# A change to a kernel

A Trainium2 kernel in Tile. Each change is traced through the code before it is run; then its result is given, and at the end why.

## The inputs

From the reference program:

~~~python
kernel_name = 'mk_decoder_postln_d1_seqx_r4_461b4e'
~~~

The reference program's inputs, by name, type and shape:

~~~text
x: float32 [8, 256, 256]
ctx_1024: float32 [8, 256, 256]
L0_attn_diff: float32 [4, 256, 256]
L0_attn_h_in_proj_w: float32 [1024, 256]
L0_attn_h_conv_w: float32 [512, 4]
L0_attn_h_conv_b: float32 [512]
L0_attn_h_x_proj_w: float32 [48, 512]
L0_attn_h_dt_proj_w: float32 [512, 16]
L0_attn_h_dt_proj_b: float32 [512]
L0_attn_h_A_log: float32 [512, 16]
L0_attn_h_D_param: float32 [512]
L0_attn_h_out_proj_w: float32 [256, 512]
L0_attn_d_in_proj_w: float32 [1024, 256]
L0_attn_d_conv_w: float32 [512, 4]
L0_attn_d_conv_b: float32 [512]
L0_attn_d_x_proj_w: float32 [48, 512]
L0_attn_d_dt_proj_w: float32 [512, 16]
L0_attn_d_dt_proj_b: float32 [512]
L0_attn_d_A_log: float32 [512, 16]
L0_attn_d_D_param: float32 [512]
L0_attn_d_out_proj_w: float32 [256, 512]
L0_xattn_Wq: float32 [256, 256]
L0_xattn_bq: float32 [256]
L0_xattn_Wk: float32 [256, 256]
L0_xattn_bk: float32 [256]
L0_xattn_Wv: float32 [256, 256]
L0_xattn_bv: float32 [256]
L0_xattn_Wo: float32 [256, 256]
L0_xattn_bo: float32 [256]
L0_xattn_W1: float32 [256, 1024]
L0_xattn_b1: float32 [1024]
L0_xattn_W2: float32 [1024, 256]
L0_xattn_b2: float32 [256]
L0_xattn_ln1_g: float32 [256]
L0_xattn_ln1_b: float32 [256]
L0_xattn_ln2_g: float32 [256]
L0_xattn_ln2_b: float32 [256]
L0_ffn_router_w: float32 [160, 256]
L0_ffn_expert_bias: float32 [160]
L0_ffn_w_gate: float32 [160, 128, 256]
L0_ffn_w_down: float32 [160, 256, 128]
L0_ffn_w_gate_shared: float32 [128, 256]
L0_ffn_w_down_shared: float32 [256, 128]
~~~

## The kernel

This version passes the check below. Parts that the changes do not touch are left out, as marked.

~~~python
from contextlib import ExitStack
import concourse.bass as bass
import concourse.tile as tile
from concourse import mybir
from concourse.bass_types import dram_disjoint_views
from concourse.masks import make_identity
from concourse._compat import with_exitstack
F32 = mybir.dt.float32
AF = mybir.ActivationFunctionType
ALU = mybir.AluOpType
AX = mybir.AxisListType
P = 128
B, S, D = 8, 256, 256
KD = D // P
TT = S // P
DI = 512
KI = DI // P
NS = 16
RK = 16
NTAP = 4
FF = 1024
KF = FF // P
NE = 160
TOPK = 8
ROUTED_SCALE = 2.5
EPS = 1e-5
NG = 4
LEAD = 3
# ... lines 29 to 39 stand in the diff
C_DTB = C_CONVB + KI
C_D = C_DTB + KI
C_ALOG = C_D + KI
C_BQ = C_ALOG + KI * NS
# ... lines 44 to 52 left out
def decoder_layer(
# ... lines 54 to 70 left out
    shared: bass.AP,
    out: bass.AP,
):
    nc = tc.nc
# ... lines 75 to 80 stand in the diff
    make_identity(nc, ident)
    eps = keep.tile([P, 1], F32, name="eps")
# ... lines 83 to 105 stand in the diff
    nc.vector.memset(ones, 1.0)
    before_me = keep.tile([P, P], F32, name="before_me")
    nc.gpsimd.affine_select(
        out=before_me, in_=ones, pattern=[[1, P]], compare_op=ALU.is_gt, fill=0.0, base=0, channel_multiplier=-1
# ... lines 110 to 117 stand in the diff
        rs = small.tile([P, TT], F32, tag="rs", name=f"rs_{name}")
        nm = small.tile([P, TT], F32, tag="nm", name=f"nm_{name}")
        nb = small.tile([P, TT], F32, tag="nb", name=f"nb_{name}")
        for c in range(TT):
# ... lines 122 to 127 stand in the diff
        for c in range(TT):
            nc.scalar.activation(nb[:, c : c + 1], nm[:, c : c + 1], AF.Identity, scale=rs[:, c : c + 1])
        return rs, nb
    def layernorm(dst, src, name):
        rs, nb = scaling(src, name)
        for c in range(TT):
            nc.scalar.activation(
                dst[:, c, :], src[:, c, :], AF.Identity, bias=nb[:, c : c + 1], scale=rs[:, c : c + 1]
            )
    def turned(src, name):
        pt = bank(f"pt_{name}").rearrange("p (k t) -> p k t", k=KD)
        for k in range(KD):
            for c in range(TT):
                nc.tensor.transpose(pt[:, k, c * P : (c + 1) * P], src[:, c, k * P : (k + 1) * P], ident)
        return pt
    def mid(row, n):
# ... lines 144 to 159 stand in the diff
            return t
        def load_x(b):
            xt = m2.tile([P, KD, S], F32, tag="xt", name=f"xt_{b}")
# ... lines 163 to 177 left out
        rt_sb = weight(router, KD, NE, "rt_sb")
        none = wts.tile([P, D], F32, name="none")
        nc.gpsimd.memset(none, BIG)
# ... lines 181 to 193 stand in the diff
        diag = wts.tile([P, KI, P], F32, name="diag")
        for k in range(KI):
            nc.vector.tensor_scalar_mul(diag[:, k, :], ident, cv[:, C_D + k : C_D + k + 1])
# ... lines 197 to 201 left out
        def head(b, xt, made):
            u = m1.tile([P, KI, S], F32, tag="u", name=f"u_{b}")
            sz = m2.tile([P, KI, S], F32, tag="sz", name=f"sz_{b}")
# ... lines 205 to 213 left out
            for j in range(KI // 2):
                pj = projected(j)
                yield
                for e in range(2):
                    k = 2 * j + e
                    nc.scalar.activation(
                        u[:, k, :], pj[:, e, :], AF.Identity, bias=cv[:, C_CONVB + k : C_CONVB + k + 1],
                        scale=cv[:, C_CONVW + (k + 1) * NTAP - 1 : C_CONVW + (k + 1) * NTAP],
# ... lines 222 to 231 left out
                    if e == 0:
                        yield
            for j in range(KI // 2):
# ... lines 235 to 243 stand in the diff
            yield
            xd = m2.tile([RK + 2 * NS, S], F32, tag="xd", name=f"xd_{b}")
            nc.scalar.copy(xd, px[: RK + 2 * NS, :S])
# ... lines 247 to 263 left out
            nc.scalar.activation(e, v, AF.Abs)
            yield
            nc.scalar.activation(e, e, AF.Exp, scale=-1.0)
# ... lines 267 to 275 stand in the diff
            nc.vector.scalar_tensor_tensor(delta, v, 0.0, delta, ALU.max, ALU.add)
            du = m2.tile([P, KI, S], F32, tag="du", name=f"du_{b}")
            nc.gpsimd.tensor_mul(du, delta, u)
# ... lines 279 to 289 left out
        def decays(b, n, made):
            for k in range(KI):
                nc.scalar.activation(
                    decay[k // 2][:, k % 2, 1:], made["delta"][:, k, 1:], AF.Exp,
                    scale=na[:, k * NS + n : k * NS + n + 1],
                )
        def scans(b, n, made):
            gf = made.pop(n)
            for j in range(KI // 2):
                part = slice(j * NT, (j + 1) * NT)
# ... lines 300 to 302 left out
        def output(b, n, made):
# ... lines 304 to 308 left out
            if n == 0:
                made["ya"] = [acc.tile([P, NT], F32, tag="acc", name=f"ya_{b}_{j}") for j in range(KI // 2)]
# ... lines 311 to 319 left out
        def rest(b, sz, ya):
# ... lines 321 to 367 left out
            pt = turned(x1, f"x1_{b}")
# ... lines 369 to 371 left out
            pq = projected(wq, x1t, "qt")
# ... lines 373 to 384 left out
            yield
            yield
            scale = 1.0 / 16.0
# ... lines 388 to 393 stand in the diff
                nc.scalar.activation(
                    prob[:, c, :], psc[:, c, :], AF.Exp, bias=top[:, c : c + 1], scale=scale,
                    accum_out=total[:, c : c + 1],
# ... lines 397 to 399 left out
            pt = turned(prob, f"prob_{b}")
# ... lines 401 to 411 left out
            at = a1.tile([P, KD, S], F32, tag="x1t", name=f"at_{b}")
# ... lines 413 to 431 left out
            for k in range(KD):
                nc.scalar.activation(
                    x2t[:, k, :], pt[:, k, :], AF.Identity, bias=cv[:, C_H1 + k : C_H1 + k + 1],
                    scale=cv[:, C_G1 + k : C_G1 + k + 1],
# ... lines 436 to 438 left out
            ht = a1.tile([P, KF, S], F32, tag="ht", name=f"ht_{b}")
            for j in range(KF // 2):
                ph = bank(f"ph_{b}_{j}").rearrange("p (e t) -> p e t", e=2)
# ... lines 442 to 464 left out
            nc.gpsimd.tensor_add(x2, x2, x1)
            yield
            yield
# ... lines 468 to 473 stand in the diff
            yield
            xt = x3_t[:, :, b * S : (b + 1) * S]
            nc.scalar.copy(xt, pt)
            pl = bank(f"pl_{b}")[:, : TT * NE].rearrange("p (c e) -> p c e", c=TT)
            for c in range(TT):
                for k in range(KD):
                    nc.tensor.matmul(
                        pl[:, c, :], xt[:, k, c * P : (c + 1) * P], rt_sb[:, k, :], start=(k == 0), stop=(k == KD - 1)
                    )
# ... lines 483 to 490 stand in the diff
            best = small.tile([P, TT, TOPK], F32, tag="best", name=f"best_{b}")
            which = small.tile([P, TT, TOPK], mybir.dt.uint32, tag="which", name=f"which_{b}")
            whichf = small.tile([P, TT, TOPK], F32, tag="whichf", name=f"whichf_{b}")
            den = small.tile([P, TT], F32, tag="den", name=f"den_{b}")
# ... lines 495 to 504 left out
            pn = bank(f"pn_{b}")
            for c in range(TT):
                at = pn[:, c * NE : (c + 1) * NE]
                nc.tensor.matmul(at, before_me, chosen[:, c, :], start=True, stop=False)
                nc.tensor.matmul(at, ones, so_far, start=False, stop=True)
                nc.gpsimd.tensor_add(so_far, so_far, chosen[:, c, :])
# ... lines 511 to 519 stand in the diff
                nc.vector.scalar_tensor_tensor(key, at, 1.0, chosen[:, c, :], ALU.add, ALU.mult)
                nc.vector.max(place[:, c, :], key)
# ... lines 522 to 531 stand in the diff
                nc.vector.tensor_tensor(
                    match, ordered[:, c, :, None].to_broadcast([P, TOPK, TOPK]),
# ... lines 534 to 550 stand in the diff
        def go(stages):
            while stages:
                try:
                    return next(stages[0])
                except StopIteration:
                    stages.pop(0)
# ... lines 557 to 568 stand in the diff
                    if b + 1 < B:
                        heads.append(head(b + 1, load_x(b + 1), rows_made[b + 1]))
                    if b == 0:
# ... lines 572 to 584 left out
                if n == 0 and b > 0:
                    before = rows_made[b - 1]
# ... lines 587 to 592 left out
                output(b, n, made)
                go(rests)
                go(heads)
# ... lines 596 to 816 stand in the diff
        return np.asarray(inputs[name])
    def columns(v, width=1):
        return v.reshape(-1, P, width).transpose(1, 0, 2).reshape(P, -1)
# ... lines 820 to 859 left out
def kernel(**inputs):
# ... lines 861 to 864 left out
    for name, a in laid_out(inputs).items():
        arrays[f"in_{name}_dram"] = a
        args.append(
            nc.dram_tensor(f"in_{name}_dram", a.shape, mybir.dt.from_np(a.dtype), kind="ExternalInput").ap()
        )
    args.append(nc.dram_tensor("out_0_dram", (B, S, D), F32, kind="ExternalOutput").ap())
# ... lines 871 to 874 left out
~~~

## The check

Each version is built for the chip and then run in the instruction-level simulator with its race detector on. The run must end, and the outputs must be finite and agree with the reference within bounds. A version can fail by a data race, a semaphore race, a deadlock, NaN or inf, wrong values, a read of memory that it has not written, or a refusal by the build. The simulator fills memory that was never written with NaN and refuses most reads of bytes that still belong to an earlier tile. Tile gives a tile its slot at its first write; tiles of one tag take their slots in the order in which the code first writes them, while other ready work may be reordered; a deadlock over slots is found when the kernel is built.

## Change 1, to the kernel above

~~~diff
--- before.py
+++ after.py
@@ -29,11 +29,14 @@
 NT = 512
 T = B * S
 NTT = T // P
-NBLK = T * TOPK // P + NE
-QB = -(-NBLK // P)
-LANES = 8
-USUAL = T * TOPK // P + NE // 2 + LANES
 PER = T // P
+AFTER = B - 2
+FIRST = 68
+FEW = 32
+GROUP = P // FEW
+MOST = T * TOPK // P + NE
+USUAL = 64
+USUAL_FEW = 20
 BIG = float(1 << 20)
 C_CONVW = 0
 C_CONVB = C_CONVW + KI * NTAP
@@ -75,6 +78,7 @@
     PSUM = bass.MemoryType.PSUM
     keep = ctx.enter_context(tc.tile_pool(name="keep", bufs=1))
     pools = {}
+    blk = ctx.enter_context(tc.tile_pool(name="blk", bufs=1))
     small = ctx.enter_context(tc.tile_pool(name="small", bufs=4))
     dram = ctx.enter_context(tc.tile_pool(name="dram", bufs=1, space=bass.MemoryType.DRAM))
     ident = keep.tile([P, P], F32, name="ident")
@@ -83,23 +87,20 @@
     nc.vector.memset(eps, EPS)
     x3_t = keep.tile([P, KD, B * S], F32, name="x3_t")
     x3_d = dram.tile([T, D], F32, name="x3_d")
-    y_d = dram.tile([NBLK * P, D], F32, name="y_d")
-    tab_d = dram.tile([NE * T, 1], F32, name="tab_d")
+    x3a_d = dram.tile([AFTER * S, D], F32, name="x3a_d")
+    y_d = dram.tile([T * TOPK, D], F32, name="y_d")
+    tab_d = dram.tile([NE * T, 2], F32, name="tab_d")
     tab_views = dram_disjoint_views(tab_d, NTT * TOPK)
-    wts_all = keep.tile([P, NTT, TOPK], F32, name="wts_all")
-    which_all = keep.tile([P, NTT, TOPK], F32, name="which_all")
-    place_all = keep.tile([P, NTT, TOPK], F32, name="place_all")
-    first_place = keep.tile([P, NE], F32, name="first_place")
-    nc.gpsimd.iota(first_place, pattern=[[T, NE]], base=0, channel_multiplier=0, allow_small_or_imprecise_dtypes=True)
+    y_views = dram_disjoint_views(y_d, FIRST + MOST + NE // GROUP)
+    pair_all = keep.tile([P, NTT, TOPK, 2], F32, name="pair_all")
     so_far = keep.tile([P, NE], F32, name="so_far")
     nc.gpsimd.iota(so_far, pattern=[[T // P, NE]], base=0, channel_multiplier=0, allow_small_or_imprecise_dtypes=True)
     tiny = keep.tile([P, 1], F32, name="tiny")
     nc.vector.memset(tiny, 1e-9)
     expert_no = keep.tile([P, NE], F32, name="expert_no")
     nc.gpsimd.iota(expert_no, pattern=[[1, NE]], base=0, channel_multiplier=0, allow_small_or_imprecise_dtypes=True)
-    pair_no = keep.tile([P, NTT, TOPK], F32, name="pair_no")
     nc.gpsimd.iota(
-        pair_no, pattern=[[P * TOPK, NTT], [1, TOPK]], base=0, channel_multiplier=TOPK,
+        pair_all[:, :, :, 0], pattern=[[P * TOPK, NTT], [1, TOPK]], base=0, channel_multiplier=TOPK,
         allow_small_or_imprecise_dtypes=True,
     )
     ones = keep.tile([P, P], F32, name="ones")
@@ -110,8 +111,12 @@
     )
     def bank(name):
         return pools["ps"].tile([P, NT], F32, tag="ps", name=name)
-    def exps():
-        return nc.scalar.preload_act_table_set("natural_log_exp_and_others")
+    loaded = [""]
+    def tables(name):
+        if loaded[0] != name:
+            nc.scalar.preload_act_table_set(name)
+        loaded[0] = name
+    EXPS = "natural_log_exp_and_others"
     def scaling(src, name):
         st = small.tile([P, TT, 6], F32, tag="st", name=f"st_{name}")
         mv = small.tile([P, TT, 2], F32, tag="mv", name=f"mv_{name}")
@@ -122,6 +127,7 @@
             nc.vector.bn_stats(st[:, c, :], src[:, c, :])
         for c in range(TT):
             nc.vector.bn_aggr(mv[:, c, :], st[:, c, :])
+        tables(EXPS)
         nc.scalar.activation(rs, mv[:, :, 1], AF.Ln, bias=eps)
         nc.scalar.activation(rs, rs, AF.Exp, scale=-0.5)
         nc.scalar.activation(nm, mv[:, :, 0], AF.Identity, scale=-1.0)
@@ -144,16 +150,17 @@
         return row[:, None, :].to_broadcast([P, n, row.shape[-1]])
     with ExitStack() as first:
         wts = first.enter_context(tc.tile_pool(name="wts", bufs=1))
-        m1 = first.enter_context(tc.tile_pool(name="m1", bufs=1))
-        m2 = first.enter_context(tc.tile_pool(name="m2", bufs=2))
-        m3 = first.enter_context(tc.tile_pool(name="m3", bufs=3))
-        m4 = first.enter_context(tc.tile_pool(name="m4", bufs=4))
         pools["ps"] = first.enter_context(tc.tile_pool(name="ps_front", bufs=2, space=PSUM))
-        acc = first.enter_context(tc.tile_pool(name="acc_front", bufs=2, space=PSUM))
-        held = first.enter_context(tc.tile_pool(name="held", bufs=1, space=PSUM))
         a1 = first.enter_context(tc.tile_pool(name="a1", bufs=1))
         a2 = first.enter_context(tc.tile_pool(name="a2", bufs=2))
         dr = first.enter_context(tc.tile_pool(name="dr", bufs=2, space=bass.MemoryType.DRAM))
+        scan = first.enter_context(ExitStack())
+        m1 = scan.enter_context(tc.tile_pool(name="m1", bufs=1, side="right"))
+        m2 = scan.enter_context(tc.tile_pool(name="m2", bufs=2, side="right"))
+        m3 = scan.enter_context(tc.tile_pool(name="m3", bufs=3, side="right"))
+        m4 = scan.enter_context(tc.tile_pool(name="m4", bufs=4, side="right"))
+        acc = scan.enter_context(tc.tile_pool(name="acc_front", bufs=2, space=PSUM, side="right"))
+        held = scan.enter_context(tc.tile_pool(name="held", bufs=1, space=PSUM, side="right"))
         def weight(src, k, n, name):
             t = wts.tile([P, k, n], F32, name=name)
             nc.sync.dma_start(t, src.rearrange("(k p) n -> p k n", p=P))
@@ -181,13 +188,9 @@
         def fill():
             w = none.shape[-1]
             v = tab_d.rearrange("(i p n) o -> p i (n o)", p=P, n=w // 2)
-            nc.sync.dma_start(v, none[:, None, : w // 2].to_broadcast([P, NE * T * 2 // (P * w), w // 2]))
-            nc.sync.dma_start(
-                y_d[USUAL * P :, :].rearrange("(p a n) d -> p a (n d)", p=P, n=w // D),
-                none[:, None, :].to_broadcast([P, (NBLK - USUAL) * D // w, w]),
-            )
+            nc.sync.dma_start(v, none[:, None, :].to_broadcast([P, NE * T * 2 // (P * w), w]))
         na = wts.tile([P, KI * NS], F32, name="na")
-        exps()
+        tables(EXPS)
         nc.scalar.activation(na, cv[:, C_ALOG : C_ALOG + KI * NS], AF.Exp)
         nc.vector.tensor_scalar_mul(na, na, -1.0)
         hb = rv[:, R_H1 : R_H1 + D]
@@ -235,9 +238,10 @@
                 pz = projected(KI // 2 + j)
                 yield
                 nc.scalar.copy(sz[:, 2 * j : 2 * j + 2, :], pz)
+            tables("silu_and_others")
             nc.scalar.activation(u, u, AF.Silu)
             nc.scalar.activation(sz, sz, AF.Silu)
-            exps()
+            tables(EXPS)
             px = bank(f"px_{b}")
             for k in range(KI):
                 nc.tensor.matmul(px[: RK + 2 * NS, :S], xp_sb[:, k, :], u[:, k, :], start=(k == 0), stop=(k == KI - 1))
@@ -267,9 +271,9 @@
             nc.scalar.activation(delta, e, AF.Identity, bias=ones[:, 0:1])
             yield
             nc.vector.scalar_tensor_tensor(e, delta, 1.0, e, ALU.subtract, ALU.subtract)
-            nc.scalar.preload_act_table_set("natural_log")
+            tables("natural_log")
             nc.scalar.activation(delta, delta, AF.Ln)
-            exps()
+            tables(EXPS)
             nc.gpsimd.tensor_sub(delta, delta, e)
             yield
             yield
@@ -388,6 +392,7 @@
             top = small.tile([P, TT], F32, tag="top", name=f"top_{b}")
             nc.vector.tensor_reduce(top, psc, AX.X, ALU.max)
             nc.scalar.activation(top, top, AF.Identity, scale=-scale)
+            tables(EXPS)
             total = small.tile([P, TT], F32, tag="total", name=f"total_{b}")
             prob = a1.tile([P, TT, S], F32, tag="prob", name=f"prob_{b}")
             for c in range(TT):
@@ -468,6 +473,8 @@
             x3 = a1.tile([P, TT, D], F32, tag="x2t", name=f"x3_{b}")
             layernorm(x3, x2, f"x3_{b}")
             nc.sync.dma_start(x3_d[b * S : (b + 1) * S, :].rearrange("(c p) d -> p c d", p=P), x3)
+            if b < AFTER:
+                nc.sync.dma_start(x3a_d[b * S : (b + 1) * S, :].rearrange("(c p) d -> p c d", p=P), x3)
             yield
             yield
             pt = turned(x3, f"x3_{b}")
@@ -483,8 +490,9 @@
             yield
             pr = a1.tile([P, TT, NE], F32, tag="pr", name=f"pr_{b}")
             nc.vector.tensor_add(pr, pl, mid(rv[:, R_EB : R_EB + NE], TT))
+            tables("sigmoid_and_others")
             nc.scalar.activation(pr, pr, AF.Sigmoid)
-            exps()
+            tables(EXPS)
             yield
             yield
             chosen = a1.tile([P, TT, NE], F32, tag="chosen", name=f"chosen_{b}")
@@ -511,9 +519,10 @@
             nc.vector.reciprocal(den, den)
             yield
             yield
-            place = place_all[:, b * TT : (b + 1) * TT, :]
+            place = small.tile([P, TT, TOPK], F32, tag="place", name=f"place_{b}")
             placei = small.tile([P, TT, TOPK], mybir.dt.int32, tag="placei", name=f"placei_{b}")
             expert = small.tile([P, TT, TOPK], mybir.dt.int32, tag="expert", name=f"expert_{b}")
+            ordered = small.tile([P, TT, TOPK], F32, tag="ordered", name=f"ordered_{b}")
             for c in range(TT):
                 at = pn[:, c * NE : (c + 1) * NE]
                 key = a1.tile([P, NE], F32, tag="key", name=f"key_{b}_{c}")
@@ -522,10 +531,7 @@
             nc.vector.tensor_scalar_add(place, place, -1.0)
             nc.vector.tensor_copy(placei, place)
             nc.vector.tensor_single_scalar(expert, placei, T.bit_length() - 1, op=ALU.logical_shift_right)
-            ordered = which_all[:, b * TT : (b + 1) * TT, :]
             nc.vector.tensor_copy(ordered, expert)
-            scattered.append(scatter(b, placei))
-            yield
             for c in range(TT):
                 i = b * TT + c
                 match = a1.tile([P, TOPK, TOPK], F32, tag="match", name=f"match_{b}_{c}")
@@ -534,17 +540,20 @@
                     whichf[:, c, None, :].to_broadcast([P, TOPK, TOPK]), ALU.is_equal,
                 )
                 nc.vector.tensor_mul(match, match, best[:, c, None, :].to_broadcast([P, TOPK, TOPK]))
-                nc.vector.tensor_reduce(wts_all[:, i, :], match, AX.X, ALU.add)
+                w = small.tile([P, TOPK], F32, tag="w", name=f"w_{b}_{c}")
+                nc.vector.tensor_reduce(w, match, AX.X, ALU.add)
                 nc.vector.tensor_scalar(
-                    wts_all[:, i, :], wts_all[:, i, :], den[:, c : c + 1], ROUTED_SCALE, ALU.mult, ALU.mult
+                    pair_all[:, i, :, 1], w, den[:, c : c + 1], ROUTED_SCALE, ALU.mult, ALU.mult
                 )
+            scattered.append(scatter(b, placei))
+            yield
         def scatter(b, placei):
             for c in range(TT):
                 for j in range(TOPK):
                     i = b * TT + c
                     nc.gpsimd.indirect_dma_start(
                         out=tab_views[i * TOPK + j], out_offset=bass.IndirectOffsetOnAxis(ap=placei[:, c, j : j + 1], axis=0),
-                        in_=pair_no[:, i, j : j + 1], in_offset=None,
+                        in_=pair_all[:, i, j, :], in_offset=None,
                     )
                     if j % 2:
                         yield
@@ -557,12 +566,139 @@
         rows_made = [{} for _ in range(B)]
         heads, rests, scattered = [], [], []
         E_ = mybir.EngineType
+        I32 = mybir.dt.int32
+        block_no = blk.tile([P, -(-MOST // P)], F32, name="block_no")
+        nc.gpsimd.iota(
+            block_no, pattern=[[P, block_no.shape[-1]]], base=0, channel_multiplier=1, allow_small_or_imprecise_dtypes=True
+        )
+        lists = {}
+        def counted(name, some):
+            total = bank(f"total_{name}")[:, :NE]
+            nc.tensor.matmul(total, ones, so_far, start=True, stop=True)
+            cnt = some([P, NE], "cnt", f"cnt_{name}")
+            nc.vector.scalar_tensor_tensor(cnt, expert_no, float(-T), total, ALU.mult, ALU.add)
+            return cnt
+        def upto(t, nblk):
+            nc.vector.tensor_tensor_scan(t, ones[:, 0:1].to_broadcast([P, NE]), nblk, 0.0, ALU.mult, ALU.add)
+            return t
+        def listed(name, q, ends, nblk, start, n, some, kept):
+            of = kept.tile([P, 1], F32, name=f"of_{name}_{q}")
+            pre = kept.tile([P, 1], F32, name=f"pre_{name}_{q}")
+            row = kept.tile([P, 1], F32, name=f"row_{name}_{q}")
+            rowi = kept.tile([P, 1], I32, name=f"rowi_{name}_{q}")
+            bn = block_no[:, q : q + 1]
+            junk = some([P, NE], "junk", f"ejunk_{name}_{q}")
+            nc.vector.tensor_scalar(junk, ends, bn, None, ALU.is_le, ALU.add, accum_out=of)
+            de = some([P, P], "de", f"de_{name}_{q}")
+            nc.vector.tensor_scalar_mul(de, ident, of)
+            pe = bank(f"pe_{name}_{q}")
+            nc.tensor.matmul(pe[:, :P], ones, de, start=True, stop=True)
+            experts_at = kept.tile([P, P], I32, name=f"experts_{name}_{q}")
+            nc.vector.tensor_copy(experts_at, pe[:, :P])
+            junk = some([P, NE], "junk", f"bjunk_{name}_{q}")
+            nc.vector.scalar_tensor_tensor(junk, ends, bn, nblk, ALU.is_le, ALU.mult, accum_out=pre)
+            nc.vector.tensor_sub(row, bn, pre)
+            if start is not None:
+                junk = some([P, NE], "junk", f"sjunk_{name}_{q}")
+                nc.vector.scalar_tensor_tensor(junk, expert_no, of, start, ALU.is_equal, ALU.mult, accum_out=pre)
+                nc.vector.tensor_add(row, row, pre)
+            nc.vector.scalar_tensor_tensor(row, of, float(T // n), row, ALU.mult, ALU.add)
+            nc.vector.tensor_copy(rowi, row)
+            yield
+            got = some([P, 2 * n], "got", f"got_{name}_{q}")
+            nc.vector.memset(got, BIG)
+            nc.gpsimd.indirect_dma_start(
+                out=got, out_offset=None, in_=tab_d.rearrange("(r n) o -> r (n o)", n=n),
+                in_offset=bass.IndirectOffsetOnAxis(ap=rowi, axis=0),
+                bounds_check=NE * T // n - 1, oob_is_err=False,
+            )
+            yield
+            yield
+            yield
+            pq = bank(f"pq_{name}_{q}")[:, : 2 * P].rearrange("p (o r) -> p o r", o=2)
+            for o in range(2):
+                nc.tensor.transpose(pq[:n, o, :], got[:, o::2], ident)
+            yield
+            per = P // n
+            pairs = kept.tile([P, P // per], I32, name=f"pairs_{name}_{q}")
+            wt = kept.tile([P, P // per], F32, name=f"wt_{name}_{q}")
+            tokens = kept.tile([P, P // per], I32, name=f"tokens_{name}_{q}")
+            for g in range(per):
+                nc.vector.tensor_copy(pairs[g * n : (g + 1) * n, :], pq[:n, 0, g::per])
+                nc.vector.tensor_copy(wt[g * n : (g + 1) * n, :], pq[:n, 1, g::per])
+            nc.vector.tensor_single_scalar(tokens, pairs, TOPK.bit_length() - 1, op=ALU.logical_shift_right)
+            lists[name, q] = experts_at, pairs, wt, tokens
+        def first_list():
+            room = a1.tile([P, KF * S], F32, tag="ht", name="room")
+            at = {}
+            def some(shape, tag, name):
+                if tag not in at:
+                    at[tag] = sum(w for _, w in at.values()), shape[1]
+                return room[:, at[tag][0] : at[tag][0] + shape[1]]
+            whole, ends = some([P, NE], "whole", ""), some([P, NE], "ends", "")
+            wholei = blk.tile([P, NE], I32, name="wholei")
+            nc.vector.tensor_copy(wholei, counted("a", some))
+            nc.vector.tensor_single_scalar(wholei, wholei, P.bit_length() - 1, op=ALU.logical_shift_right)
+            nc.vector.tensor_copy(whole, wholei)
+            upto(ends, whole)
+            done = blk.tile([P, NE], F32, name="done")
+            nc.vector.tensor_sub(done, whole, ends)
+            nc.vector.tensor_scalar_add(done, done, float(FIRST))
+            nc.vector.scalar_tensor_tensor(done, done, 0.0, whole, ALU.max, ALU.min)
+            lists["done"] = done
+            yield
+            yield from listed("a", 0, ends, whole, None, P, some, blk)
+        def other_lists(kept, temps):
+            def some(shape, tag, name):
+                return temps.tile(shape, F32, tag=tag, name=name)
+            done = lists["done"]
+            cnt = counted("b", some)
+            nc.vector.scalar_tensor_tensor(cnt, done, float(-P), cnt, ALU.mult, ALU.add)
+            cnti, lefti = (kept.tile([P, NE], I32, name=n) for n in ("cnti", "lefti"))
+            whole, left, nblk, ends, few, few_ends, start = (
+                kept.tile([P, NE], F32, name=n)
+                for n in ("whole_b", "left", "nblk", "ends_b", "few", "few_ends", "start_c")
+            )
+            nc.vector.tensor_copy(cnti, cnt)
+            nc.vector.tensor_single_scalar(lefti, cnti, P - 1, op=ALU.bitwise_and)
+            nc.vector.tensor_single_scalar(cnti, cnti, P.bit_length() - 1, op=ALU.logical_shift_right)
+            nc.vector.tensor_copy(whole, cnti)
+            nc.vector.tensor_copy(left, lefti)
+            nc.vector.scalar_tensor_tensor(nblk, left, float(FEW), whole, ALU.is_gt, ALU.add)
+            upto(ends, nblk)
+            yield
+            lists["b"] = ends, nblk, done, P, some, kept
+            more = listed("b", 0, *lists["b"])
+            next(more)
+            nc.vector.tensor_single_scalar(few, left, 0.0, op=ALU.is_gt)
+            nc.vector.scalar_tensor_tensor(few, left, float(FEW), few, ALU.is_le, ALU.mult)
+            upto(few_ends, few)
+            nc.vector.tensor_add(start, done, whole)
+            nc.vector.tensor_scalar_mul(start, start, float(GROUP))
+            rest_of, few_rest = (kept.tile([P, 1], F32, name=n) for n in ("rest_of", "few_rest"))
+            nc.vector.tensor_scalar_add(rest_of, ends[:, NE - 1 : NE], float(-USUAL))
+            nc.vector.tensor_scalar_add(few_rest, few_ends[:, NE - 1 : NE], float(-USUAL_FEW * GROUP))
+            nc.vector.tensor_tensor(rest_of, rest_of, few_rest, ALU.max)
+            nc.vector.tensor_scalar(rest_of, rest_of, 0.0, 1.0, ALU.max, ALU.add)
+            resti = kept.tile([P, 1], I32, name="resti")
+            nc.vector.tensor_copy(resti, rest_of)
+            lists["more"] = resti
+            lists["c"] = few_ends, few, start, FEW, some, kept
+            few_more = listed("c", 0, *lists["c"])
+            next(few_more)
+            yield
+            while True:
+                a, c = next(more, 0), next(few_more, 0)
+                if a == 0 and c == 0:
+                    return
+                yield
         with tc.manual_schedule(engines={E_.PE, E_.Activation, E_.DVE, E_.Pool}):
             for _ in head(0, xt0, rows_made[0]):
                 pass
             nc.gpsimd.tensor_add(hb, hb, rv[:, R_B2 : R_B2 + D])
             steps = [(b, n) for b in range(B) for n in range(NS)]
             ahead = 0
+            listing = None
             for i, (b, n) in enumerate(steps):
                 made = rows_made[b]
                 if n == 0:
@@ -596,221 +732,208 @@
                 go(scattered)
                 if len(rests) > 1:
                     go(rests)
-            rests.append(rest(B - 1, made["sz"], made["ya"]))
-            while rests:
+                if b == AFTER + 1 and len(rests) == 1 and not scattered:
+                    listing = [first_list()] if listing is None else listing
+                    go(listing)
+            while listing:
+                go(listing)
+            while len(rests):
                 go(rests)
-            while scattered:
-                go(scattered)
-    I32 = mybir.dt.int32
-    blk = ctx.enter_context(tc.tile_pool(name="blk", bufs=1))
-    pools["ps"] = ctx.enter_context(tc.tile_pool(name="ps", bufs=4, space=PSUM))
-    acc = ctx.enter_context(tc.tile_pool(name="acc", bufs=4, space=PSUM))
-    b2 = ctx.enter_context(tc.tile_pool(name="b2", bufs=2))
-    b3 = ctx.enter_context(tc.tile_pool(name="b3", bufs=3))
-    b4 = ctx.enter_context(tc.tile_pool(name="b4", bufs=4))
-    sh = blk.tile([P, KD * P + D], F32, name="sh")
-    nc.sync.dma_start(sh, shared)
-    nblk = blk.tile([P, NE], F32, name="nblk")
-    nblki = blk.tile([P, NE], I32, name="nblki")
-    upto = blk.tile([P, NE], F32, name="upto")
-    total = bank("total")[:, :NE]
-    nc.tensor.matmul(total, ones, so_far, start=True, stop=True)
-    nc.vector.tensor_sub(nblk, total, first_place)
-    nc.vector.tensor_scalar_add(nblk, nblk, float(P - 1))
-    nc.vector.tensor_copy(nblki, nblk)
-    nc.vector.tensor_single_scalar(nblki, nblki, 7, op=ALU.logical_shift_right)
-    nc.vector.tensor_copy(nblk, nblki)
-    nc.vector.tensor_tensor_scan(upto, ones[:, 0:1].to_broadcast([P, NE]), nblk, 0.0, ALU.mult, ALU.add)
-    moved = blk.tile([P, NE], F32, name="moved")
-    nc.vector.tensor_sub(moved, upto, nblk)
-    nc.vector.scalar_tensor_tensor(moved, moved, float(P), first_place, ALU.mult, ALU.subtract)
-    slot = blk.tile([P, NTT, TOPK], F32, name="slot")
-    sloti = blk.tile([P, NTT, TOPK], I32, name="sloti")
-    turn = blk.tile([P, QB], I32, name="turn")
-    nc.gpsimd.iota(turn, pattern=[[P, QB]], base=0, channel_multiplier=1)
-    lanei = blk.tile([P, QB], I32, name="lanei")
-    nc.vector.tensor_single_scalar(lanei, turn, LANES - 1, op=ALU.bitwise_and)
-    nc.vector.tensor_single_scalar(turn, turn, LANES.bit_length() - 1, op=ALU.logical_shift_right)
-    step = blk.tile([P, QB], F32, name="step")
-    nc.vector.tensor_copy(step, turn)
-    block_no = blk.tile([P, QB], F32, name="block_no")
-    nc.vector.tensor_copy(block_no, lanei)
-    leni = blk.tile([P, 1], I32, name="leni")
-    lane_len = blk.tile([P, 1], F32, name="lane_len")
-    nc.vector.tensor_scalar_add(lane_len, upto[:, NE - 1 : NE], float(LANES - 1))
-    nc.vector.tensor_copy(leni, lane_len)
-    nc.vector.tensor_single_scalar(leni, leni, LANES.bit_length() - 1, op=ALU.logical_shift_right)
-    nc.vector.tensor_copy(lane_len, leni)
-    lane_ends = blk.tile([P, LANES], F32, name="lane_ends")
-    for i in range(LANES):
-        nc.vector.tensor_scalar_mul(lane_ends[:, i : i + 1], lane_len, float(i + 1))
-    nc.vector.scalar_tensor_tensor(
-        block_no, block_no, lane_len, step, ALU.mult, ALU.add
-    )
-    past = blk.tile([P, QB], F32, name="past")
-    nc.vector.tensor_scalar(past, step, lane_len, float(2 * NBLK), ALU.is_ge, ALU.mult)
-    nc.vector.tensor_add(block_no, block_no, past)
-    of_expert = blk.tile([P, QB], F32, name="of_expert")
-    row = blk.tile([P, QB], F32, name="row")
-    rowi = blk.tile([P, QB], I32, name="rowi")
-    for q in range(QB):
-        junk = b2.tile([P, NE], F32, tag="junk", name=f"bjunk_{q}")
-        nc.vector.scalar_tensor_tensor(
-            junk, upto, block_no[:, q : q + 1], nblk, ALU.is_le, ALU.mult, accum_out=row[:, q : q + 1]
-        )
-        junk = b2.tile([P, NE], F32, tag="junk", name=f"ejunk_{q}")
-        nc.vector.tensor_scalar(
-            junk, upto, block_no[:, q : q + 1], None, ALU.is_le, ALU.add, accum_out=of_expert[:, q : q + 1]
-        )
-    nc.vector.tensor_sub(row, block_no, row)
-    nc.vector.scalar_tensor_tensor(row, of_expert, float(PER), row, ALU.mult, ALU.add)
-    nc.vector.tensor_copy(rowi, row)
-    pairs = blk.tile([P, QB * P], I32, name="pairs")
-    tokens = blk.tile([P, QB * P], I32, name="tokens")
-    experts_at = blk.tile([P, QB * P], I32, name="experts_at")
-    of_row = blk.tile([P, QB * P], F32, name="of_row")
-    for q in range(QB):
-        got = b2.tile([P, P], F32, tag="got", name=f"got_{q}")
-        nc.vector.memset(got, BIG)
-        nc.gpsimd.indirect_dma_start(
-            out=got, out_offset=None, in_=tab_d.rearrange("(r n) o -> r (n o)", n=P),
-            in_offset=bass.IndirectOffsetOnAxis(ap=rowi[:, q : q + 1], axis=0),
-            bounds_check=NE * PER - 1, oob_is_err=False,
-        )
-        pq = bank(f"pq_{q}")
-        nc.tensor.transpose(pq[:, :P], got, ident)
-        nc.vector.tensor_copy(pairs[:, q * P : (q + 1) * P], pq[:, :P])
-        de = b2.tile([P, P], F32, tag="de", name=f"de_{q}")
-        nc.vector.tensor_scalar_mul(de, ident, of_expert[:, q : q + 1])
-        pe = bank(f"pe_{q}")
-        nc.tensor.matmul(pe[:, :P], ones, de, start=True, stop=True)
-        nc.vector.tensor_copy(of_row[:, q * P : (q + 1) * P], pe[:, :P])
-    nc.vector.tensor_single_scalar(tokens, pairs, 3, op=ALU.logical_shift_right)
-    same = blk.tile([P, QB * P], F32, name="same")
-    nc.vector.memset(same[:, :LANES], 0.0)
-    nc.vector.tensor_tensor(same[:, LANES:], of_row[:, LANES:], of_row[:, : QB * P - LANES], ALU.is_equal)
-    nc.vector.scalar_tensor_tensor(of_row, same, float(NE), of_row, ALU.mult, ALU.max)
-    nc.vector.tensor_copy(experts_at, of_row)
-    we = [blk.tile([P, KD * P + D], F32, name=f"we{i}") for i in range(LANES)]
-    xg = [blk.tile([P, D], F32, name=f"xg{i}") for i in range(LANES)]
-    for t in xg:
-        nc.gpsimd.memset(t, 0.0)
-    diags = blk.tile([P, NTT, TOPK, P], F32, name="diags")
-    hs = blk.tile([P, T], F32, name="hs")
-    def fetch(i):
-        w = we[i % LANES]
-        ev = nc.values_load(
-            experts_at[0:1, i : i + 1], engines=[mybir.EngineType.SP], min_val=0, max_val=NE - 1,
-            skip_runtime_bounds_check_because="the number past the last expert makes the DMA skip",
-        )
-        nc.sync.dma_start(
-            w, experts[bass.ds(ev, 1), :, :].rearrange("o p n -> p (o n)"),
-            bounds_check="skip_entire_dma",
-        )
-        nc.gpsimd.indirect_dma_start(
-            out=xg[i % LANES], out_offset=None, in_=x3_d,
-            in_offset=bass.IndirectOffsetOnAxis(ap=tokens[:, i : i + 1], axis=0),
-            bounds_check=T - 1, oob_is_err=False,
-        )
-    def block(i):
-        w = we[i % LANES]
-        x = xg[i % LANES]
-        pt = bank(f"bt_{i}")[:, : KD * P]
-        for k in range(KD):
-            nc.tensor.transpose(pt[:, k * P : (k + 1) * P], x[:, k * P : (k + 1) * P], ident)
-        xt = b3.tile([P, KD * P], F32, tag="bx", name=f"bx_{i}")
-        nc.vector.tensor_copy(xt, pt)
-        ph = bank(f"bh_{i}")[:, :P]
-        for k in range(KD):
-            nc.tensor.matmul(
-                ph, w[:, k * P : (k + 1) * P], xt[:, k * P : (k + 1) * P], start=(k == 0), stop=(k == KD - 1)
+            before = rows_made[B - 1]
+            rests.append(rest(B - 1, before["sz"], before["ya"]))
+            for _ in range(3):
+                next(rests[0])
+            scan.close()
+            bx = ctx.enter_context(tc.tile_pool(name="bx", bufs=3, side="right"))
+            bo = ctx.enter_context(tc.tile_pool(name="bo", bufs=6, side="right"))
+            bw = ctx.enter_context(tc.tile_pool(name="bw", bufs=1, side="right"))
+            kept = ctx.enter_context(tc.tile_pool(name="kept", bufs=1, side="right"))
+            temps = ctx.enter_context(tc.tile_pool(name="temps", bufs=2, side="right"))
+            bp = ctx.enter_context(tc.tile_pool(name="bp", bufs=2, space=PSUM, side="right"))
+            NW, NX = 12, 8
+            we = [bw.tile([P, KD * P + D], F32, name=f"we{i}") for i in range(NW)]
+            xg = [bw.tile([P, D], F32, name=f"xg{i}") for i in range(NX)]
+            for t in xg:
+                nc.gpsimd.memset(t, 0.0)
+            sh = bw.tile([P, KD * P + D], F32, name="sh")
+            nc.sync.dma_start(sh, shared)
+            used = [0, 0]
+            under = {}
+            def needs(turn):
+                return GROUP if turn[0] == "c" else 1
+            def fetch(turn):
+                kind, i = turn
+                cols = P // GROUP if kind == "c" else P
+                experts_at, pairs, wt, tokens = lists[kind, i // cols]
+                i %= cols
+                ws = []
+                for g in range(needs(turn)):
+                    w = we[used[0] % NW]
+                    used[0] += 1
+                    k = i * GROUP + g if kind == "c" else i
+                    ev = nc.values_load(
+                        experts_at[0:1, k : k + 1], engines=[E_.SP], min_val=0, max_val=NE - 1,
+                        skip_runtime_bounds_check_because="the number past the last expert makes the DMA skip",
+                    )
+                    nc.sync.dma_start(
+                        w, experts[bass.ds(ev, 1), :, :].rearrange("o p n -> p (o n)"),
+                        bounds_check="skip_entire_dma",
+                    )
+                    ws.append(w)
+                xi = xg[used[1] % NX]
+                used[1] += 1
+                src = x3a_d if kind == "a" else x3_d
+                nc.gpsimd.indirect_dma_start(
+                    out=xi, out_offset=None, in_=src,
+                    in_offset=bass.IndirectOffsetOnAxis(ap=tokens[:, i : i + 1], axis=0),
+                    bounds_check=src.shape[0] - 1, oob_is_err=False,
+                )
+                under[turn] = dict(ws=ws, x=xi, pairs=pairs[:, i : i + 1], wt=wt[:, i : i + 1])
+            def turn_x(turn):
+                t = under[turn]
+                name = f"{turn[0]}_{turn[1]}"
+                pt = bp.tile([P, NT], F32, tag="bt", name=f"bt_{name}")[:, : KD * P]
+                for k in range(KD):
+                    nc.tensor.transpose(pt[:, k * P : (k + 1) * P], t["x"][:, k * P : (k + 1) * P], ident)
+                t["xt"] = bx.tile([P, KD * P], F32, tag="bx", name=f"bx_{name}")
+                nc.vector.tensor_copy(t["xt"], pt)
+            def inner(turn):
+                t = under[turn]
+                name = f"{turn[0]}_{turn[1]}"
+                ph = bp.tile([P, NT], F32, tag="bh", name=f"bh_{name}")[:, :P]
+                n = P // needs(turn)
+                for g, w in enumerate(t["ws"]):
+                    for k in range(KD):
+                        nc.tensor.matmul(
+                            ph[:, g * n : (g + 1) * n], w[:, k * P : (k + 1) * P],
+                            t["xt"][:, k * P + g * n : k * P + (g + 1) * n], start=(k == 0), stop=(k == KD - 1),
+                        )
+                t["g"] = bx.tile([P, P], F32, tag="bg", name=f"bg_{name}")
+                tables("silu_and_others")
+                nc.scalar.activation(t["g"], ph, AF.Silu)
+            def outer(turn, odd):
+                t = under[turn]
+                name = f"{turn[0]}_{turn[1]}"
+                py = bp.tile([P, NT], F32, tag="by", name=f"by_{name}")[:, :D]
+                n = P // needs(turn)
+                for g, w in enumerate(t["ws"]):
+                    nc.tensor.matmul(
+                        py[g * n : (g + 1) * n, :], t["g"][:, g * n : (g + 1) * n], w[:, KD * P :], start=True, stop=True
+                    )
+                t["y"] = bo.tile([P, D], F32, tag="bo", name=f"bo_{name}")
+                if odd:
+                    nc.scalar.activation(t["y"], py, AF.Identity, scale=t["wt"])
+                else:
+                    nc.vector.tensor_scalar_mul(t["y"], py, t["wt"])
+            def store(turn):
+                t = under.pop(turn)
+                kind, i = turn
+                view = i + {"a": 0, "b": FIRST, "c": FIRST + MOST}[kind]
+                nc.gpsimd.indirect_dma_start(
+                    out=y_views[view], out_offset=bass.IndirectOffsetOnAxis(ap=t["pairs"], axis=0),
+                    in_=t["y"], in_offset=None, bounds_check=T * TOPK - 1, oob_is_err=False,
+                )
+            def go_through(turns, between):
+                n = len(turns)
+                fetched = 0
+                for s in range(-2, n + 1):
+                    while fetched < min(n, max(s, 0) + NX - 1) and (
+                        sum(needs(t) for t in turns[max(s, 0) : fetched + 1]) <= NW
+                    ):
+                        fetch(turns[fetched])
+                        fetched += 1
+                    if 0 <= s + 2 < n:
+                        turn_x(turns[s + 2])
+                    if 0 <= s + 1 < n:
+                        inner(turns[s + 1])
+                    if 0 <= s < n:
+                        outer(turns[s], s % 2)
+                    if 0 <= s - 1 < n:
+                        store(turns[s - 1])
+                    between(s)
+            usual = [("a", i) for i in range(FIRST)] + [("b", i) for i in range(USUAL)]
+            usual += [("c", i) for i in range(USUAL_FEW)]
+            chain = [rests, scattered, [other_lists(kept, temps)]]
+            links = 35 + TT * TOPK // 2 + 8
+            gone = [0]
+            def sums(b):
+                if b % 2 == 0:
+                    t0 = b * S
+                    ph = bank(f"sh_{b}")
+                    for k in range(KD):
+                        nc.tensor.matmul(
+                            ph, sh[:, k * P : (k + 1) * P], x3_t[:, k, t0 : t0 + NT], start=(k == 0), stop=(k == KD - 1)
+                        )
+                    tables("silu_and_others")
+                    hs = temps.tile([P, NT], F32, tag="hs", name=f"hs_{b}")
+                    nc.scalar.activation(hs, ph, AF.Silu)
+                    lists["hs"] = hs
+                    yield
+                pn = bank(f"yn_{b}").rearrange("p (c d) -> p c d", c=TT)
+                for c in range(TT):
+                    i = (b % 2) * TT + c
+                    nc.tensor.matmul(pn[:, c, :], lists["hs"][:, i * P : (i + 1) * P], sh[:, KD * P :], start=True, stop=True)
+                yield
+                part = lists["base"][:, b * TT : (b + 1) * TT, :]
+                nc.vector.tensor_add(part, part, pn)
+                yield
+            summing = []
+            def beside(s):
+                if s < 0:
+                    return
+                gone[0] += 1
+                want = links * gone[0] / (FIRST - NX - 4)
+                while gone_links[0] < want and any(chain):
+                    for stages in chain:
+                        if stages:
+                            go(stages)
+                            break
+                    gone_links[0] += 1
+                if s == FIRST - NX - 2:
+                    for stages in chain:
+                        while stages:
+                            go(stages)
+                    first.close()
+                    tail = ctx.enter_context(tc.tile_pool(name="tail", bufs=1))
+                    pools["ps"] = ctx.enter_context(tc.tile_pool(name="ps", bufs=2, space=PSUM))
+                    base = tail.tile([P, NTT, D], F32, name="base")
+                    nc.sync.dma_start(base, x3_d.rearrange("(i p) d -> p i d", p=P))
+                    lists["base"] = base
+                if s >= FIRST:
+                    if (s - FIRST) % 2 == 0 and not summing and len(summed) < B:
+                        summing.append(sums(len(summed)))
+                        summed.append(0)
+                    go(summing)
+            summed, gone_links = [], [0]
+            go_through(usual, beside)
+            while summing or len(summed) < B:
+                if not summing:
+                    summing.append(sums(len(summed)))
+                    summed.append(0)
+                go(summing)
+    loaded[0] = ""
+    more = nc.values_load(lists["more"][0:1, 0:1], min_val=1, max_val=MOST + NE)
+    with tc.If(more > 1):
+        with tc.manual_schedule(engines={E_.PE, E_.Activation, E_.DVE, E_.Pool}):
+            for kind in ("b", "c"):
+                for q in range(1, -(-MOST // P) if kind == "b" else -(-NE // P)):
+                    for _ in listed(kind, q, *lists[kind]):
+                        pass
+            turns = [("b", i) for i in range(USUAL, MOST)] + [("c", i) for i in range(USUAL_FEW, NE // GROUP)]
+            go_through(turns, lambda s: None)
+    loaded[0] = ""
+    y8s = ctx.enter_context(tc.tile_pool(name="y8s", bufs=3))
+    with tc.manual_schedule(engines={E_.PE, E_.Activation, E_.DVE, E_.Pool}):
+        for b in range(B):
+            y8 = y8s.tile([P, TT, TOPK, D], F32, tag="y8", name=f"y8_{b}")
+            nc.sync.dma_start(
+                y8, y_d[b * S * TOPK : (b + 1) * S * TOPK, :].rearrange("(c p j) d -> p c j d", p=P, j=TOPK)
             )
-        g = b3.tile([P, P], F32, tag="bg", name=f"bg_{i}")
-        nc.scalar.activation(g, ph, AF.Silu)
-        py = acc.tile([P, NT], F32, tag="acc", name=f"by_{i}")[:, :D]
-        nc.tensor.matmul(py, g, w[:, KD * P :], start=True, stop=True)
-        y = b4.tile([P, D], F32, tag="bo", name=f"bo_{i}")
-        if i % 2:
-            nc.scalar.copy(y, py)
-        else:
-            nc.vector.tensor_copy(y, py)
-        nc.sync.dma_start(y_d[i * P : (i + 1) * P, :], y)
-    def slots():
-        lo = blk.tile([P, NTT * TOPK], I32, name="lo")
-        bi = blk.tile([P, NTT * TOPK], I32, name="bi")
-        bf = blk.tile([P, NTT * TOPK], F32, name="bf")
-        lane = blk.tile([P, NTT * TOPK], F32, name="lane")
-        flat = sloti.rearrange("p i j -> p (i j)")
-        nc.vector.tensor_copy(flat, slot.rearrange("p i j -> p (i j)"))
-        nc.vector.tensor_single_scalar(lo, flat, P - 1, op=ALU.bitwise_and)
-        nc.vector.tensor_single_scalar(bi, flat, P.bit_length() - 1, op=ALU.logical_shift_right)
-        nc.vector.tensor_copy(bf, bi)
-        nc.vector.tensor_scalar(lane, bf, lane_ends[:, 0:1], None, ALU.is_ge)
-        for i in range(1, LANES - 1):
-            nc.vector.scalar_tensor_tensor(lane, bf, lane_ends[:, i : i + 1], lane, ALU.is_ge, ALU.add)
-        jump = blk.tile([P, 1], F32, name="jump")
-        nc.vector.tensor_scalar(jump, lane_len, float(-LANES), 1.0, ALU.mult, ALU.add)
-        nc.vector.tensor_scalar_mul(lane, lane, jump)
-        nc.vector.scalar_tensor_tensor(bf, bf, float(LANES), lane, ALU.mult, ALU.add)
-        lof = lane
-        nc.vector.tensor_copy(lof, lo)
-        nc.vector.scalar_tensor_tensor(bf, bf, float(P), lof, ALU.mult, ALU.add)
-        nc.vector.tensor_copy(flat, bf)
-    def aside(i):
-        for j in range(TOPK):
-            nc.vector.tensor_scalar_mul(diags[:, i, j, :], ident, wts_all[:, i, j : j + 1])
-            junk = b2.tile([P, NE], F32, tag="junk", name=f"sjunk_{i}_{j}")
-            nc.vector.scalar_tensor_tensor(
-                junk, expert_no, which_all[:, i, j : j + 1], moved, ALU.is_equal, ALU.mult,
-                accum_out=slot[:, i, j : j + 1],
-            )
-        nc.vector.tensor_add(slot[:, i, :], slot[:, i, :], place_all[:, i, :])
-        if i % 4 == 0:
-            ph = bank(f"sh_{i}")
-            t0 = i * P
-            for k in range(KD):
-                nc.tensor.matmul(
-                    ph, sh[:, k * P : (k + 1) * P], x3_t[:, k, t0 : t0 + NT], start=(k == 0), stop=(k == KD - 1)
-                )
-            nc.scalar.activation(hs[:, t0 : t0 + NT], ph, AF.Silu)
-    for i in range(LANES - 1):
-        fetch(i)
-    for i in range(USUAL):
-        if i + LANES - 1 < USUAL:
-            fetch(i + LANES - 1)
-        block(i)
-        if i % 8 == 4 and i // 8 < NTT:
-            aside(i // 8)
-        if i == 8 * NTT:
-            slots()
-    more = nc.values_load(leni[0:1, 0:1], min_val=1, max_val=NBLK // LANES)
-    with tc.If(more > USUAL // LANES):
-        for i in range(USUAL, USUAL + LANES - 1):
-            fetch(i)
-        for i in range(USUAL, NBLK):
-            if i + LANES - 1 < NBLK:
-                fetch(i + LANES - 1)
-            block(i)
-    tc.keep_in_program_order(exps())
-    for b in range(B):
-        xs = b2.tile([P, TT, D], F32, tag="xs", name=f"xs_{b}")
-        nc.sync.dma_start(xs, x3_d[b * S : (b + 1) * S, :].rearrange("(c p) d -> p c d", p=P))
-        on = b2.tile([P, TT, D], F32, tag="on", name=f"on_{b}")
-        pn = acc.tile([P, NT], F32, tag="acc", name=f"yn_{b}").rearrange("p (c d) -> p c d", c=TT)
-        for c in range(TT):
-            i = b * TT + c
-            y8 = b4.tile([P, TOPK, D], F32, tag="y8", name=f"y8_{i}")
-            for j in range(TOPK):
-                nc.gpsimd.indirect_dma_start(
-                    out=y8[:, j, :], out_offset=None, in_=y_d,
-                    in_offset=bass.IndirectOffsetOnAxis(ap=sloti[:, i, j : j + 1], axis=0),
-                )
-            nc.tensor.matmul(pn[:, c, :], hs[:, i * P : (i + 1) * P], sh[:, KD * P :], start=True, stop=False)
-            for j in range(TOPK):
-                nc.tensor.matmul(pn[:, c, :], diags[:, i, j, :], y8[:, j, :], start=False, stop=(j == TOPK - 1))
-        nc.vector.tensor_add(xs, xs, pn)
-        layernorm(on, xs, f"on_{b}")
-        nc.sync.dma_start(out[b].rearrange("(c p) d -> p c d", p=P), on)
+            on = y8s.tile([P, TT, D], F32, tag="on", name=f"on_{b}")
+            nc.vector.tensor_reduce(on, y8.rearrange("p c j d -> p c d j"), AX.X, ALU.add)
+            nc.vector.tensor_add(on, on, lists["base"][:, b * TT : (b + 1) * TT, :])
+            layernorm(on, on, f"on_{b}")
+            nc.sync.dma_start(out[b].rearrange("(c p) d -> p c d", p=P), on)
 def laid_out(inputs):
     import numpy as np
     def get(name):
~~~

### Trace

1. Hunks, in order.
- Constants: `FIRST` 68, `FEW` 32, `GROUP` 4, `MOST` 128 + 160 = 288, `USUAL` 64, `USUAL_FEW` 20, `AFTER` 6.
- Pool `blk` moves early. `x3a_d` is added, `y_d` is indexed by pair, and `tab_d` holds two floats. `pair_all` replaces `pair_no` and `wts_all`.
- `tables()` replaces `exps()`. The scan pools move to the right side and close early. `fill()` is rewritten.
- `rest` stores `x3a_d`, makes `place`, `ordered` and `w` local, and scatters after the weights.
- New `counted`, `listed`, `first_list`, `other_lists`; new block loop `go_through`, with `sums` beside it; new `If` body and final sum.

2. Fill. `v` has n = 128, o = 2, so its last dim is 256. i = 160·2048/(128·128) = 20, and the broadcast count is 160·2048·2/(128·256) = 20. The whole of `tab_d` gets BIG in both columns. The shapes agree.

3. The scatter reads `pair_all[:, i, j, :]`. Column 0 is written by the iota and column 1 by `tensor_scalar(pair_all[:, i, :, 1], w, ...)`. `scattered.append` now follows that loop, so both columns are written first.

4. Counts. `so_far` begins as 16·e on each of 128 partitions, so the ones-matmul gives 2048·e plus the count; `cnt` adds −T·e. When is it read for list "a"? `b == AFTER + 1 and len(rests) == 1 and not scattered`: batch 5's rest and its scatters have been issued, and the rest left is batch 6's. Its `so_far` update is close to its end, while `first_list` reads at its first advance. If a few tokens of batch 6 did count, `x3a_d` could miss them; whether batch 6 is still early depends on yields left out. With rest 5 only just popped, rest 6 has had at most a few advances beyond its first. The printed order supports six batches.

5. `first_list` scratch: whole 160, ends 160, cnt 160, junk 160, de 128, got 256, in all 1024 columns of `room`'s 2048. Reused tags return the same columns, serialised by dependency. `room` shares tag "ht" at one buffer with rest 6's `ht`. Could `ht` be first written while `room` still has later uses? The list takes about seven advances, one per step. `ht` comes after attention, the second norm and many yields. A tie-up would need rest 6 that far along; the yields between are partly left out, and nothing printed shows it.

6. Banks in front: tag "ps" has two slots. `listed` takes `pe` and `pq` and reads each before yielding, so it holds none over a yield. At b = 7 no head is appended (`if b + 1 < B`), so only rest 6 may hold banks across a yield. Later the chain runs `rests`, then `scattered`, then `other_lists`, one at a time.

7. Lists. `done` = clamp(68 − blocks before, 0, whole). "b" covers the remaining whole blocks plus a tail when left > 32; "c" covers tails of 1 to 32. Row for "c": of·64 + bn − pre + 4·(done+whole), in 32-entry rows. Every pair is in exactly one block. For a block past the end, `of` = 160 and the row exceeds `NE * T // n - 1`, so `got` stays BIG from its memset. BIG pairs (1048576) and tokens (131072) exceed their bounds and are skipped.

8. Transposes: `got[:, o::2]` is [128, n], output [n, 128]. For n = 32, `pq[:n, 0, g::per]` is [32, 32] copied to partitions 32g. Starts 0, 32, 64, 96; source PSUM, destination SBUF. Entry r of block 4i+g lands at partition 32g + r, column i. This matches `ph[:, g*n:...]` and `py[g*n:...]`.

9. PSUM accumulation. `inner` opens groups in one bank at disjoint columns, each closed before the next. The Trainium skill's PSUM page says `first_mm` clears bits, not data, so finished columns stay. `outer` writes quadrant g alone with `start=True`; it reads the full column of g, K = 128, so there are no row tiles to collide.

10. Weight slots, twelve, round robin. At s = 0 the loop has fetched turns 0..6. At s, the limit `sum(needs(turns[s : fetched+1])) <= NW` counts all turns whose `outer` is not yet traced, so a reused slot belongs to a turn below s. In the "c" run, s, s+1, s+2 take 12, so turn s+2 is fetched before `turn_x`. `xg`: turns s..s+6 in eight slots. These close.

11. Are `we` tiles ever read unwritten? They have no memset, and a skipped DMA writes nothing. A skip in the first twelve turns needs fewer than twelve whole blocks from 12288 pairs. An even routing gives 77 per expert and no whole block, which would read unwritten memory. A skewed routing gives up to 96. The choice of 68, 64 and 20 groups of small tails fits strong skew: 132 blocks plus 80 small tails. The router values are not printed, so this remains the largest open risk. Later skips leave finite old weights.

12. When is list "b" needed? Fetch of turn 68 needs s + 7 > 68, so s = 62. At s = `FIRST - NX - 2` = 58 the chain is drained, and `lists["b", 0]`, `lists["c", 0]` exist. Then `first.close()`; later code uses `ident`, `x3_t`, `small`, `blk`, right-side pools and the new "ps". `base` reads `x3_d` after all rests.

13. Scan closing: three advances of rest 7, then `scan.close()`. Whether `sz` and `ya` are last read by then stands in lines left out. PSUM afterwards: ps 2 + three tags × 2 = 8 banks, which fits exactly.

14. Space: `y8s` takes 3·(16+2) = 54 KiB, `base` 16, `x3_t` 16, `bw` 24+8+2, `bo` 6, `bx` 4.5, far below 208 KiB with the small rest. In front, `blk` adds a few KiB while removed tiles give back about 2.7 KiB; the total cannot be formed.

15. `y_views` has 68 + 288 + 40 entries; the largest index is 68 + 288 + 39. The views' writes hit distinct rows, since each pair appears once. `y_d` is read after all of them, the `If` included. Every row is written: `more > 1` exactly when blocks exceed 64 or small tails exceed 80. In the `If`, q reaches 2 for "b" (287 // 128) and 1 for "c" (39 // 32), and both are listed there.

16. Final sum: `y8` is viewed as p c d j and reduced over j. `base` includes x3 and the shared part, since `sums` runs for all eight b before the end. In-place `layernorm(on, on)` takes its statistics first. Activation sets are loaded in traced order, and `loaded` is cleared around the `If`.

17. Weighing. Indices, slots and banks agree. The riskiest new access is the first read of `we`, closed only if at least twelve whole blocks exist in list "a", which the chosen constants suggest; next are the shared "ht" slot and the three advances before `scan.close()`. No certain fault was found, so the forecast is a pass.

Verdict before the run: it passes the check (chance of passing: 70 in 100).

### Result

The version deadlocked.

~~~text
DeadlockException: Deadlock detected!
Tile ht_6_4573 (needed by I-4598, InstActivation from kernel.py::457) is waiting for a slot of tag 'ht' of pool 'a1' (bufs=1); all of that tag's slots are held by room_4579.
Tile ph_6_2_4611 (needed by I-4612, InstMatmult from kernel.py::450) is waiting for a slot of tag 'ps' of pool 'ps_front' (bufs=2); all of that tag's slots are held by ph_6_0_4574, ph_6_1_4600.
If the tiles on a line above must be live at the same time, raise bufs= for their tag or give some of them another tag.
  line 994, in kernel: with tile.TileContext(nc) as tc:
~~~

## Trying a fix

The message says that `ht_6` needs the one "ht" slot of pool `a1`, which `room` holds, while `ph_6_2` needs a bank and `ph_6_0` and `ph_6_1` hold both. The numbers give the order: `ht_6` (4573) is created before `room` (4579), but `room` is written first, since the first write of `ht_6` is I-4598. Step 5 of the trace placed that write much later. The new line `room = a1.tile(..., tag="ht")` sets this off: later stages of `listed` still use `room`, likely behind the matmul I-4612, whose banks cannot empty before `ht_6` exists. The list needs scratch that rest 6 has finished with. Delaying it would risk counting batch 6 in `so_far`. The tags "prob" and "x1t" hold 512 columns each, precede `ht`, and next serve rest 7, appended after the list is drained.

~~~diff
--- before.py
+++ after.py
@@ -630,10 +630,13 @@
             lists[name, q] = experts_at, pairs, wt, tokens
         def first_list():
-            room = a1.tile([P, KF * S], F32, tag="ht", name="room")
-            at = {}
+            room_a = a1.tile([P, TT * S], F32, tag="prob", name="room_a")
+            room_b = a1.tile([P, KD * S], F32, tag="x1t", name="room_b")
+            spots = {
+                "whole": (room_a, 0), "ends": (room_a, NE), "cnt": (room_a, 2 * NE), "junk": (room_a, 2 * NE),
+                "de": (room_b, 0), "got": (room_b, P),
+            }
             def some(shape, tag, name):
-                if tag not in at:
-                    at[tag] = sum(w for _, w in at.values()), shape[1]
-                return room[:, at[tag][0] : at[tag][0] + shape[1]]
+                room, at = spots[tag]
+                return room[:, at : at + shape[1]]
             whole, ends = some([P, NE], "whole", ""), some([P, NE], "ends", "")
             wholei = blk.tile([P, NE], I32, name="wholei")
~~~

`ht_6` no longer competes with the list. The scratch takes 480 and 384 of 512 columns, so no slot grows; `junk` reuses the columns of `cnt`, last read before it. Likely the earlier tiles of both tags are finished by the time `ht_6` is created. Remaining risks are a late read of `at_6` in left-out lines, the closing of the scan pools during rest 7, and unwritten weight slots, none of which the build has yet cleared. Chance of passing: 66 in 100.

The patched version passed the check.

The run confirms that the list and `ht_6` no longer compete, so the patch cures the fault for the check; the patched version was not run on a chip. That the earlier tiles of "prob" and "x1t" are finished when the list begins is a guess at left-out lines. Tile makes the scratch wait for their last uses in any case, and the pass shows that this wait closes no deadlock. The cost is small: the sharing moves to "prob" and "x1t", and `cnt` and `junk` now share columns.

## Why change 1 failed

Tile gives a tile its slot at its first write, as the check states, so the tile requested first need not hold it. A one-buffer tag that two interleaved generators share is safe only if the holder's last use can be reached without an instruction that waits for the slot. Under `tc.manual_schedule`, which names PE, the list's later matmul and transposes likely stand behind the blocked one. Before the change no list was built beside the rests, and of the printed lines only `rest` wrote the tag "ht".

On a chip. The build stops while the instructions are being ordered, so no program exists and nothing reaches a chip.

The trace in hindsight. Step 4 went wrong, and step 5 rested on it. Step 4 assumed "With rest 5 only just popped, rest 6 has had at most a few advances". The start condition also requires `not scattered`. `rest` appends its scatter just before its last printed yield, and `scatter` yields at every odd `j`: 2·8/2 = 8 yields. While these drain, `go(rests)` runs in every step, so rest 6 moves on; the code itself lets the list begin many stages in. The message agrees: `room_4579` is numbered after `ht_6_4573` and `ph_6_0_4574`, so rest 6 had already reached its `ht` stage.

Step 5 asked the right question about the shared slot, then closed it with "nothing printed shows it". The printed tag, `a1` at `bufs=1`, and scratch kept across several yields called for the stages to be counted.

Step 6 noted that rest 6 may hold banks across a yield but did not follow the wait on two "ps" slots. Its claim that `listed` reads `pe` and `pq` before yielding is false for `pq`: a `yield` stands between the transposes into `pq` and the copies out of it, so `listed` does hold a bank over a yield, although the message names only `ph_6` tiles as holders. Step 17's "Indices, slots and banks agree" falls with steps 4 to 6. Step 11's possible read of unwritten `we` is another of the trace's suspicions: those lines stand in the patched version, whose run did not report it.

To carry over. When a change borrows a one-buffer tag for scratch kept across yields, find which interleaved generator writes that tag first, counting the stages its start condition lets the others run, and check that in-order engines can reach the scratch's last use.
